# A change to a kernel

A Trainium2 kernel in raw Bass. Each change is traced through the code before it is run; then its result is given, and at the end why.

## The inputs

The reference program's inputs, by name, type and shape:

~~~text
L0_attn_x: float32 [2, 2048, 256]
L0_attn_Wq: float32 [2, 128, 256]
L0_attn_Wk: float32 [128, 256]
L0_attn_Wv: float32 [128, 256]
L0_attn_Wo: float32 [256, 256]
L0_ffn_Wg: float32 [256, 8]
L0_ffn_bg: float32 [8]
L0_ffn_Wt: float32 [256, 1]
L0_ffn_bt: float32 [1]
L0_ffn_W1: float32 [8, 256, 1024]
L0_ffn_b1: float32 [8, 1024]
L0_ffn_W2: float32 [8, 1024, 256]
L0_ffn_b2: float32 [8, 256]
L0_c: float32 [2, 256]
L0_wmod: float32 [256, 1536]
~~~

## The kernel

This version passes the check below. Parts that the changes do not touch are left out, as marked.

~~~python
from contextlib import ExitStack
import concourse.bass as bass
from concourse import mybir
F32 = mybir.dt.float32
F32R = mybir.dt.float32r
ALU = mybir.AluOpType
ACT = mybir.ActivationFunctionType
AX_X = mybir.AxisListType.X
P = 128
B, T, D = 2, 2048, 256
HS, NH = 128, 2
E, FF = 8, 1024
KD = D // P
NT = T // P
TILES = B * NT
FT = FF // P
UNIT = 4
UTOK = UNIT * P
UNITS = TILES // UNIT
QKV = (NH + 2) * HS
ROT = (NH + 1) * HS
SCALE = float(HS) ** -0.5
EPS = 1e-5
XS = 6
NG = E + 1
MAX_THRESHOLD = 0.125
def groups_of(t):
    return (t + 2) // 2
def blocks_of(t, g):
    return range(2 * g, min(2 * g + 2, t + 1))
def step_stages(s):
    ok = lambda t: 0 <= t < NT
    pv = []
    if ok(s - 1):
        n = groups_of(s - 1)
        pv = [("T", s - 1, 0)]
        for g in range(1, n):
            pv.append(("T", s - 1, g))
            pv.append(("PV", s - 1, g - 1))
        pv.append(("PV", s - 1, n - 1))
    half = max(3, (len(pv) // 4) * 2 + 1)
    stages = [("normT", s)] * (ok(s + 2) or ok(s - 3))
    stages += pv[:1]
    stages += [("O", s - 2)] * ok(s - 2)
    stages += [("scores", s, 0)] * ok(s)
    stages += pv[1:2]
    stages += [("softmax", s, 0)] * ok(s)
    stages += [("qkv", s + 1)] * ok(s + 1)
    stages += [("gate", s - 3)] * ok(s - 3)
    stages += [("hT", s + 2)] * ok(s + 2)
    stages += pv[2:half]
    stages += [("h2", s - 3)] * ok(s - 3)
    stages += [("rope", s + 1)] * ok(s + 1)
    stages += [("Y", s - 2)] * ok(s - 2)
    stages += [("norm", s)] * (ok(s + 3) or ok(s - 2))
    stages += [("scores", s, 1)] * ok(s)
    stages += pv[half:half + 4]
    stages += [("softmax", s, 1)] * ok(s)
    stages += [("rotT", s + 1)] * ok(s + 1)
    stages += pv[half + 4:]
    stages += [("xn", s)] * (ok(s + 3) or ok(s - 2))
    return [(*stage, 0)[:3] for stage in stages]
PLAN = [stage for s in range(-3, NT + 3) for stage in step_stages(s)]
def count_stages():
    at, total = {}, {}
    for kind, t, g in PLAN:
        total[kind] = total.get(kind, 0) + 1
        at[kind, t, g] = total[kind]
    return at, total
AT, TOTAL = count_stages()
def turns(kinds, banks):
    bank, before, last = {}, {}, [None] * banks
    for n, stage in enumerate(stage for stage in PLAN if stage[0] in kinds):
        bank[stage], before[stage] = n % banks, last[n % banks]
        last[n % banks] = stage
    return bank, before
T_BANK, T_BEFORE = turns(("T", "normT"), 2)
_, M_BEFORE = turns(("qkv", "Y", "rotT"), 1)
def adaln_block(nc, x, wqkvT, woT, wgt, bgt, w1, b1, w2, b2, c, wmod, cos, sin, ident, mask, lo_rows, out):
    xf = x.rearrange("b (t p) d -> p (b t) d", p=P)
    of = out.rearrange("b (t p) d -> p (b t) d", p=P)
    x1_dram = nc.dram_tensor("x1_scratch", [P, TILES, D], F32).ap()
    outer = ExitStack()
    with outer:
        def sem(name):
            return outer.enter_context(nc.semaphore(name))
        def psum(name, shape):
            return outer.enter_context(nc.psum_tensor(name, shape, F32))
        def keep(name, shape, dt=F32):
            return outer.enter_context(nc.sbuf_tensor(name, shape, dt))
        score_ps = psum("score_ps", [P, 4, 512])
        tr_ps = psum("tr_ps", [P, 2, 512])
        o_ps = psum("o_ps", [P, 512])
        m_ps = psum("m_ps", [P, 512])
        h2_hi = keep("h2_hi", [P, KD, TILES * P], F32R)
        h2_lo = keep("h2_lo", [P, KD, TILES * P], F32R)
        w1_raw = keep("w1_raw", [P, KD, FF])
        ident_sb = keep("ident_sb", [P, P])
        logits = keep("logits", [P, TILES, NG])
        gates = keep("gates", [P, TILES, E])
        gb_rows = keep("gb_rows", [P, B, D])
        b1_cols = keep("b1_cols", [P, E * FT])
        s_ld = [sem(f"s_ld{i}") for i in range(14)]
        (l_ident, l_c, l_wmod, l_wqkv, l_wo, l_cos, l_sin, l_mask, l_wgt, l_bgt, l_b1, l_w1, l_b2, l_lor) = s_ld
        s_x = [sem(f"s_x{i}") for i in range(XS)]
        s_st = [sem(f"s_st{i}") for i in range(2)]
        s_pre_e = sem("s_pre_e")
        s_pre_a = sem("s_pre_a")
        s_pre_d = sem("s_pre_d")
        s_pre_p = sem("s_pre_p")
        s_batch = sem("s_batch")
        pe_scores, pe_T, pe_PV = sem("pe_scores"), sem("pe_T"), sem("pe_PV")
        pe_qkv, pe_rotT, pe_Y, pe_gate = sem("pe_qkv"), sem("pe_rotT"), sem("pe_Y"), sem("pe_gate")
        pe_normT = sem("pe_normT")
        act_exp, act_T, act_O = sem("act_exp"), sem("act_T"), sem("act_O")
        act_hT, act_qkv, act_V = sem("act_hT"), sem("act_qkv"), sem("act_V")
        act_rot, act_h2, act_ln, act_rstd = sem("act_rot"), sem("act_h2"), sem("act_ln"), sem("act_rstd")
        dve_max, dve_negmax = sem("dve_max"), sem("dve_negmax")
        dve_T, dve_O, dve_rot = sem("dve_T"), sem("dve_O"), sem("dve_rot")
        dve_logits, act_hf = sem("dve_logits"), sem("act_hf")
        dve_recip, dve_y0, dve_x1 = sem("dve_recip"), sem("dve_y0"), sem("dve_x1")
        dve_stats, dve_norm = sem("dve_stats"), sem("dve_norm")
        pool_sin, dve_even = sem("pool_sin"), sem("dve_even")
        pool_cos, dve_odd = sem("pool_cos"), sem("dve_odd")
        pool_hT, pool_V, pool_h2 = sem("pool_hT"), sem("pool_V"), sem("pool_h2")
        pool_ln, dve_xn = sem("pool_ln"), sem("dve_xn")
        s_gate = sem("s_gate")
        s_gexp = sem("s_gexp")
        s_b2 = sem("s_b2")
        s_wst, s_wtr, s_wtc, s_init, s_acc = (sem("s_wst"), sem("s_wtr"), sem("s_wtc"),
                                              sem("s_init"), sem("s_acc"))
        s_first1, s_first2 = sem("s_first1"), sem("s_first2")
        l_w2 = sem("l_w2")
        split_chain, w_split = sem("split_chain"), sem("w_split")
        up_done, up_free, lo_done, h_free = sem("up_done"), sem("up_free"), sem("lo_done"), sem("h_free")
        g_done = sem("g_done")
        down_done, dve_first, dve_evict = sem("down_done"), sem("dve_first"), sem("dve_evict")
        act_evict, pool_first, pool_evict = sem("act_evict"), sem("pool_first"), sem("pool_evict")
        pool_scaled, pool_out = sem("pool_scaled"), sem("pool_out")
        l_x1 = [sem(f"l_x1_{i}") for i in range(2)]
        s_out = [sem(f"s_out{i}") for i in range(2)]
        def wait_alone(eng, *waits):
            waits = [(w, v if isinstance(v, int) else eng.to_reg(v)) for w, v in waits]
            eng.wait_ge(l_ident, 16)
            for w in waits:
                eng.wait_ge(*w)
        attention = ExitStack()
        with attention:
            def sb(name, shape, dt=F32):
                return attention.enter_context(nc.sbuf_tensor(name, shape, dt))
            k_hi, k_lo = sb("k_hi", [P, T], F32R), sb("k_lo", [P, T], F32R)
            v_hi, v_lo = sb("v_hi", [P, NT, HS], F32R), sb("v_lo", [P, NT, HS], F32R)
            probs = sb("probs", [P, 2, NH, T])
            wmod_raw = probs[:, 0, :, :].rearrange("p h t -> p (h t)")[:, 0:KD * 6 * D].rearrange(
                "p (k n) -> p k n", k=KD)
            wqkv_raw = probs[:, 1, 0, 0:KD * QKV].rearrange("p (k n) -> p k n", k=KD)
            s_rows = probs[:, 1, 1, 0:KD * B * P].rearrange("p (k b n) -> p k b n", k=KD, b=B)
            gates_raw = probs[:, 1, 1, 1024:2048].rearrange("p (b n) -> p b n", b=B)
            gates_abs = probs[:, 1, 0, 1024:2048].rearrange("p (b n) -> p b n", b=B)
            pT_hi, pT_lo = sb("pT_hi", [P, 2, 512], F32R), sb("pT_lo", [P, 2, 512], F32R)
            cos_sb, sin_sb = sb("cos_sb", [P, NT, HS // 2]), sb("sin_sb", [P, NT, HS // 2])
            wqkv_hi, wqkv_lo = sb("wqkv_hi", [P, KD, QKV], F32R), sb("wqkv_lo", [P, KD, QKV], F32R)
            wo_raw, wo_ga = sb("wo_raw", [P, NH, D]), sb("wo_ga", [P, NH, D])
            wo_hi, wo_lo = sb("wo_hi", [P, NH, D], F32R), sb("wo_lo", [P, NH, D], F32R)
            ga_rows = sb("ga_rows", [P, B, D])
            mask_raw, mask_r, ident_r = sb("mask_raw", [P, P]), sb("mask_r", [P, P], F32R), sb("ident_r", [P, P], F32R)
            wgt_sb = sb("wgt_sb", [P, KD, NG])
            c_cols = sb("c_cols", [P, KD, B])
            c_exp, c_sig, c_rec, s_cols = (sb(n, [P, KD, B]) for n in ("c_exp", "c_sig", "c_rec", "s_cols"))
            mod_cols = sb("mod_cols", [P, B, 4, KD])
            mod_b = sb("mod_b", [P, 4, KD])
            x_sb = sb("x_sb", [P, XS, D])
            x1_sb, y0_sb = sb("x1_sb", [P, 2, D]), sb("y0_sb", [P, D])
            xn = sb("xn", [P, 2, D])
            hf = sb("hf", [P, 2, KD, P])
            hT_hi, hT_lo = sb("hT_hi", [P, KD, P], F32R), sb("hT_lo", [P, KD, P], F32R)
            qkv = sb("qkv", [P, QKV])
            rot_c, rot_s, rot = sb("rot_c", [P, ROT]), sb("rot_s", [P, ROT]), sb("rot", [P, ROT])
            q_hi, q_lo = sb("q_hi", [P, 2, NH * P], F32R), sb("q_lo", [P, 2, NH * P], F32R)
            o_hi, o_lo = sb("o_hi", [P, NH * P], F32R), sb("o_lo", [P, NH * P], F32R)
            top, neg = sb("top", [P, 2]), sb("neg", [P, 2])
            sums, rsums = sb("sums", [P, 4, NH]), sb("rsums", [P, NH])
            stats, mv = sb("stats", [P, 2, 6]), sb("mv", [P, 2, 2])
            var_eps, ln_v, rs0, rs1, rs2, rs3, rstd = (sb(n, [P, 2]) for n in (
                "var_eps", "ln_v", "rs0", "rs1", "rs2", "rs3", "rstd"))
            ok = lambda t: 0 <= t < NT
            def done(sem_, b, kind, t, g=0, times=1, minus=0):
                return (sem_, b * (TOTAL[kind] * times) + AT[kind, t, g] * times - minus)
            def batch_end(eng, b):
                wait_alone(eng, (act_h2, b * NT + NT), (pool_h2, b * NT + NT), (dve_logits, b * NT + NT),
                           (s_st[0], b * (NT // 2 * 16) + NT // 2 * 16), (s_st[1], b * (NT // 2 * 16) + NT // 2 * 16))
            attention_block = ExitStack()
            block = attention_block.enter_context(nc.Block())
            @block.sync
            def _(sp):
                sp.dma_start(ident_sb[:], ident).then_inc(l_ident, 16)
                sp.dma_start(c_cols[:], c).then_inc(l_c, 16)
                sp.dma_start(wmod_raw, wmod.rearrange("(k p) n -> p k n", p=P)).then_inc(l_wmod, 16)
                sp.dma_start(wqkv_raw, wqkvT.rearrange("(k p) n -> p k n", p=P)).then_inc(l_wqkv, 16)
                sp.dma_start(wo_raw[:], woT.rearrange("(h p) n -> p h n", p=P)).then_inc(l_wo, 16)
                sp.dma_start(cos_sb[:], cos.rearrange("(t p) n -> p t n", p=P)).then_inc(l_cos, 16)
                sp.dma_start(sin_sb[:], sin.rearrange("(t p) n -> p t n", p=P)).then_inc(l_sin, 16)
                sp.dma_start(mask_raw[:], mask).then_inc(l_mask, 16)
                sp.dma_start(wgt_sb[:], wgt.rearrange("(k p) n -> p k n", p=P)).then_inc(l_wgt, 16)
                sp.dma_start(b1_cols[:], b1).then_inc(l_b1, 16)
                sp.dma_start(w1_raw[:], w1[0].rearrange("(k p) n -> p k n", p=P)).then_inc(l_w1, 16)
                with sp.Fori(0, B) as b:
                    for t in range(NT + XS):
                        if t >= XS:
                            sp.wait_ge(*done(dve_x1, b, "Y", t - XS))
                            sp.dma_start(x1_dram[:, bass.ds(b * NT + (t - XS), 1), :],
                                         x1_sb[:, (t - XS) % 2:(t - XS) % 2 + 1, :]).then_inc(s_st[t % 2], 16)
                        if t < NT:
                            sp.dma_start(x_sb[:, t % XS:t % XS + 1, :],
                                         xf[:, bass.ds(b * NT + t, 1), :]).then_inc(s_x[t % XS], 16)
                    batch_end(sp, b)
            def x_loaded(b, t):
                per = len(range(t % XS, NT, XS))
                return s_x[t % XS], b * (per * 16) + (t // XS + 1) * 16
            @block.tensor
            def _(pe):
                pe.wait_ge(l_wmod, 16)
                pe.wait_ge(s_pre_d, 4)
                for m, part in enumerate((1, 0, 4, 3)):
                    for j in range(KD):
                        for k in range(KD):
                            last = nc.tensor.matmul(m_ps[:, (m * KD + j) * B:(m * KD + j + 1) * B],
                                                    wmod_raw[:, k, part * D + j * P:part * D + (j + 1) * P],
                                                    s_cols[:, k, :], start=(k == 0), stop=(k == KD - 1))
                last.then_inc(s_pre_e, 1)
                for b in range(B):
                    for n, part in enumerate((2, 5)):
                        for k in range(KD):
                            last = nc.tensor.matmul(score_ps[:, b, n * D:(n + 1) * D], s_rows[:, k, b, :],
                                                    wmod_raw[:, k, part * D:(part + 1) * D],
                                                    start=(k == 0), stop=(k == KD - 1))
                last.then_inc(s_pre_e, 1)
                pe.wait_ge(s_pre_p, 2)
                pe.wait_ge(l_wgt, 16)
                def m_bank_free(b, stage):
                    was = M_BEFORE[stage]
                    if was:
                        reader = {"qkv": act_V, "Y": dve_x1, "rotT": dve_rot}[was[0]]
                        pe.wait_ge(*done(reader, b, *was))
                def t_bank_free(b, stage):
                    was = T_BEFORE[stage]
                    if was:
                        pe.wait_ge(*done(dve_T if was[0] == "T" else act_hf, b, *was))
                with pe.Fori(0, B) as b:
                    pe.wait_ge(s_batch, b * 4 + 4)
                    for stage in PLAN:
                        kind, t, g = stage
                        if kind == "scores":
                            if g == 0:
                                pe.wait_ge(*done(act_rot, b, "rotT", t, 0, 2))
                                pe.wait_ge(*done(dve_rot, b, "rotT", t))
                            if (t, g) != (0, 0):
                                pe.wait_ge(*done(act_exp, b, "softmax", *((t, 0) if g else (t - 1, 1))))
                            L = (t + 1) * P
                            q1, q2 = (q[:, t % 2, g * P:(g + 1) * P] for q in (q_hi, q_lo))
                            for c0 in range(0, L, 512):
                                w = min(512, L - c0)
                                o = score_ps[:, c0 // 512, 0:w]
                                diag = c0 + w == L
                                nc.tensor.matmul(o, q1, k_hi[:, c0:c0 + w], start=True, stop=False)
                                nc.tensor.matmul(o, q1, k_lo[:, c0:c0 + w], start=False, stop=False)
                                last = nc.tensor.matmul(o, q2, k_hi[:, c0:c0 + w], start=False, stop=not diag)
                                if diag:
                                    last = nc.tensor.matmul(score_ps[:, c0 // 512, w - P:w], ident_r[:],
                                                            mask_r[:], start=False, stop=True)
                            last.then_inc(pe_scores, 1)
                        elif kind == "T":
                            if g == 0:
                                pe.wait_ge(*done(act_exp, b, "softmax", t, 1))
                            t_bank_free(b, stage)
                            for j in blocks_of(t, g):
                                for h in range(NH):
                                    c0 = ((j % 2) * NH + h) * P
                                    last = nc.tensor.transpose(tr_ps[:, T_BANK[stage], c0:c0 + P],
                                                               probs[:, t % 2, h, j * P:(j + 1) * P], ident_sb[:])
                            last.then_inc(pe_T, 1)
                        elif kind == "PV":
                            slot = AT["T", t, g] % 2
                            pe.wait_ge(*done(dve_T, b, "T", t, g))
                            if g == 0:
                                if t > 0:
                                    pe.wait_ge(*done(dve_O, b, "O", t - 1))
                                if ok(t - 2):
                                    pe.wait_ge(*done(dve_logits, b, "gate", t - 2))
                                pe.wait_ge(*done(act_V, b, "qkv", t))
                                pe.wait_ge(*done(pool_V, b, "qkv", t))
                            o = o_ps[:, 0:NH * P]
                            for j in blocks_of(t, g):
                                r = slice((j % 2) * NH * P, (j % 2 + 1) * NH * P)
                                nc.tensor.matmul(o, v_hi[:, j, :], pT_hi[:, slot, r], start=(j == 0), stop=False)
                                nc.tensor.matmul(o, v_hi[:, j, :], pT_lo[:, slot, r], start=False, stop=False)
                                last = nc.tensor.matmul(o, v_lo[:, j, :], pT_hi[:, slot, r], start=False,
                                                        stop=(j == t))
                            last.then_inc(pe_PV, 1)
                        elif kind == "gate":
                            if ok(t + 1):
                                pe.wait_ge(*done(dve_O, b, "O", t + 1))
                            pe.wait_ge(*done(act_hf, b, "normT", t + 3))
                            for k in range(KD):
                                last = nc.tensor.matmul(o_ps[:, NH * P:NH * P + NG], hf[:, 1, k, :],
                                                        wgt_sb[:, k, :], start=(k == 0), stop=(k == KD - 1))
                            last.then_inc(pe_gate, 1)
                        elif kind == "qkv":
                            pe.wait_ge(*done(act_hT, b, "hT", t))
                            pe.wait_ge(*done(pool_hT, b, "hT", t))
                            m_bank_free(b, stage)
                            n = 0
                            for k in range(KD):
                                for a, w in ((hT_hi, wqkv_hi), (hT_hi, wqkv_lo), (hT_lo, wqkv_hi)):
                                    last = nc.tensor.matmul(m_ps[:], a[:, k, :], w[:, k, :], start=(n == 0),
                                                            stop=(n == 3 * KD - 1))
                                    n += 1
                            last.then_inc(pe_qkv, 1)
                        elif kind == "Y":
                            pe.wait_ge(*done(dve_O, b, "O", t))
                            m_bank_free(b, stage)
                            for h in range(NH):
                                for n, (a, w) in enumerate(((o_hi, wo_hi), (o_hi, wo_lo), (o_lo, wo_hi))):
                                    last = nc.tensor.matmul(m_ps[:, h * D:(h + 1) * D], a[:, h * P:(h + 1) * P],
                                                            w[:, h, :], start=(n == 0), stop=(n == 2))
                            last.then_inc(pe_Y, 1)
                        elif kind == "rotT":
                            pe.wait_ge(*done(dve_even, b, "rope", t))
                            pe.wait_ge(*done(dve_odd, b, "rope", t))
                            m_bank_free(b, stage)
                            for h in range(NH + 1):
                                last = nc.tensor.transpose(m_ps[:, h * P:(h + 1) * P], rot[:, h * P:(h + 1) * P],
                                                           ident_sb[:])
                            last.then_inc(pe_rotT, 1)
                        elif kind == "normT":
                            pe.wait_ge(*done(dve_xn, b, "xn", t - 1))
                            t_bank_free(b, stage)
                            for i, tile in enumerate((t + 2, t - 3)):
                                if ok(tile):
                                    for k in range(KD):
                                        c0 = (i * KD + k) * P
                                        last = nc.tensor.transpose(tr_ps[:, T_BANK[stage], c0:c0 + P],
                                                                   xn[:, i, k * P:(k + 1) * P], ident_sb[:])
                            last.then_inc(pe_normT, 1)
                    batch_end(pe, b)
            @block.scalar
            def _(act):
                act.preload_act_table_set("natural_log_exp_and_others")
                act.wait_ge(l_c, 16)
                nc.scalar.activation(c_exp[:], c_cols[:], ACT.Exp, scale=-1.0).then_inc(s_pre_a, 1)
                with act.Fori(0, B) as b:
                    for kind, t, g in PLAN:
                        if kind == "softmax":
                            act.wait_ge(*done(dve_negmax, b, "softmax", t, g))
                            if ok(t - 2):
                                act.wait_ge(*done(pe_PV, b, "PV", t - 2, groups_of(t - 2) - 1))
                            elif t == 0 and g == 0:
                                act.wait_ge(s_batch, b * 4 + 4)
                            L = (t + 1) * P
                            nc.scalar.activation(probs[:, t % 2, g, 0:L],
                                                 score_ps[:].rearrange("p c n -> p (c n)")[:, 0:L], ACT.Exp,
                                                 bias=neg[:, g:g + 1], scale=SCALE,
                                                 accum_out=sums[:, t % 4, g:g + 1]).then_inc(act_exp, 1)
                        elif kind == "T":
                            n = len(blocks_of(t, g)) * NH * P
                            slot = AT["T", t, g] % 2
                            act.wait_ge(*done(pe_T, b, "T", t, g))
                            before = AT["T", t, g] - 2
                            if before >= 1:
                                act.wait_ge(pe_PV, b * TOTAL["PV"] + before)
                            nc.scalar.activation(pT_hi[:, slot, 0:n], tr_ps[:, T_BANK[kind, t, g], 0:n],
                                                 ACT.Copy).then_inc(act_T, 1)
                        elif kind == "O":
                            act.wait_ge(*done(pe_PV, b, "PV", t, groups_of(t) - 1))
                            if t > 0:
                                act.wait_ge(*done(pe_Y, b, "Y", t - 1))
                            nc.scalar.activation(o_hi[:], o_ps[:, 0:NH * P], ACT.Copy).then_inc(act_O, 1)
                        elif kind == "hT":
                            act.wait_ge(*done(act_hf, b, "normT", t - 2))
                            if t > 0:
                                act.wait_ge(*done(pe_qkv, b, "qkv", t - 1))
                            nc.scalar.activation(hT_hi[:], hf[:, 0, :, :], ACT.Copy).then_inc(act_hT, 1)
                        elif kind == "qkv":
                            act.wait_ge(*done(pe_qkv, b, "qkv", t))
                            if t > 0:
                                act.wait_ge(*done(pool_cos, b, "rope", t - 1))
                                act.wait_ge(*done(pool_sin, b, "rope", t - 1))
                                act.wait_ge(*done(pool_V, b, "qkv", t - 1))
                            nc.scalar.activation(qkv[:], m_ps[:], ACT.Copy).then_inc(act_qkv, 1)
                            nc.scalar.activation(v_hi[:, t, :], m_ps[:, ROT:QKV], ACT.Copy).then_inc(act_V, 1)
                        elif kind == "norm":
                            act.wait_ge(*done(pool_ln, b, "norm", t, 0, 5, 4))
                            nc.scalar.activation(ln_v[:], var_eps[:], ACT.Ln).then_inc(act_ln, 1)
                            act.wait_ge(*done(act_ln, b, "norm", t))
                            nc.scalar.activation(rs0[:], ln_v[:], ACT.Exp, scale=-0.5).then_inc(act_rstd, 1)
                        elif kind == "rotT":
                            act.wait_ge(*done(pe_rotT, b, "rotT", t))
                            if ok(t - 2):
                                act.wait_ge(*done(pe_scores, b, "scores", t - 2, 1))
                            nc.scalar.activation(q_hi[:, t % 2, :], m_ps[:, 0:NH * P],
                                                 ACT.Copy).then_inc(act_rot, 1)
                            nc.scalar.activation(k_hi[:, t * P:(t + 1) * P], m_ps[:, NH * P:ROT],
                                                 ACT.Copy).then_inc(act_rot, 1)
                        elif kind == "normT":
                            act.wait_ge(*done(pe_normT, b, "normT", t))
                            if ok(t + 1):
                                act.wait_ge(*done(pool_hT, b, "hT", t + 1))
                            if ok(t - 4):
                                act.wait_ge(*done(pool_h2, b, "h2", t - 4))
                                act.wait_ge(*done(pe_gate, b, "gate", t - 4))
                            if t == -2:
                                act.wait_ge(s_batch, b * 4 + 4)
                            for i, tile in enumerate((t + 2, t - 3)):
                                if ok(tile):
                                    for k in range(KD):
                                        c0 = (i * KD + k) * P
                                        last = nc.scalar.activation(
                                            hf[:, i, k, :], tr_ps[:, T_BANK[kind, t, g], c0:c0 + P], ACT.Identity,
                                            scale=mod_b[:, 2 * i, k:k + 1], bias=mod_b[:, 2 * i + 1, k:k + 1])
                            last.then_inc(act_hf, 1)
                        elif kind == "h2":
                            wait_alone(act, done(act_hf, b, "normT", t + 3))
                            nc.scalar.activation(h2_hi[:, :, bass.ds(b * T + t * P, P)], hf[:, 1, :, :],
                                                 ACT.Copy).then_inc(act_h2, 1)
                    batch_end(act, b)
            @block.vector
            def _(dve):
                made = [0]
                def step(ins):
                    made[0] += 1
                    ins.then_inc(s_pre_d, 1)
                    dve.wait_ge(s_pre_d, made[0])
                dve.wait_ge(s_pre_a, 1)
                step(nc.vector.tensor_scalar_add(c_sig[:], c_exp[:], 1.0))
                step(nc.vector.reciprocal(c_rec[:], c_sig[:]))
                step(nc.vector.tensor_tensor(s_cols[:], c_cols[:], c_rec[:], ALU.mult))
                step(nc.vector.tensor_copy(s_rows, s_cols[:].unsqueeze(3).broadcast_to([P, KD, B, P])))
                dve.wait_ge(l_ident, 16)
                step(nc.vector.tensor_copy(ident_r[:], ident_sb[:]))
                dve.wait_ge(l_mask, 16)
                step(nc.vector.tensor_copy(mask_r[:], mask_raw[:]))
                step(nc.vector.memset(mv[:], 0.0))
                dve.wait_ge(s_pre_e, 1)
                step(nc.vector.tensor_copy(mod_cols[:].rearrange("p b m j -> p (m j) b"),
                                           m_ps[:, 0:4 * KD * B].rearrange("p (n b) -> p n b", b=B)))
                step(nc.vector.tensor_scalar_add(mod_cols[:, :, 0, :], mod_cols[:, :, 0, :], 1.0))
                step(nc.vector.tensor_scalar_add(mod_cols[:, :, 2, :], mod_cols[:, :, 2, :], 1.0))
# ... lines 448 to 457 left out
                with dve.Fori(0, B) as b:
# ... lines 459 to 468 left out
                    for kind, t, g in PLAN:
                        if kind == "softmax":
                            dve.wait_ge(*done(pe_scores, b, "scores", t, g))
                            L = (t + 1) * P
                            nc.vector.reduce_max(top[:, g:g + 1],
# ... lines 474 to 476 left out
                            nc.vector.tensor_scalar(neg[:, g:g + 1], top[:, g:g + 1], -SCALE, None,
                                                    ALU.mult).then_inc(dve_negmax, 1)
                        elif kind == "T":
                            n = len(blocks_of(t, g)) * NH * P
                            slot = AT["T", t, g] % 2
                            dve.wait_ge(*done(act_T, b, "T", t, g))
                            nc.vector.tensor_tensor(pT_lo[:, slot, 0:n], tr_ps[:, T_BANK[kind, t, g], 0:n],
                                                    pT_hi[:, slot, 0:n].bitcast(F32),
                                                    ALU.subtract).then_inc(dve_T, 1)
                        elif kind == "O":
                            dve.wait_ge(*done(act_O, b, "O", t))
                            nc.vector.tensor_tensor(o_lo[:], o_ps[:, 0:NH * P], o_hi[:].bitcast(F32),
                                                    ALU.subtract).then_inc(dve_O, 1)
                        elif kind == "gate":
                            dve.wait_ge(*done(pe_gate, b, "gate", t))
                            nc.vector.tensor_copy(logits[:, bass.ds(b * NT + t, 1), :],
                                                  o_ps[:, NH * P:NH * P + NG].unsqueeze(1)).then_inc(dve_logits, 1)
                        elif kind == "rope":
                            turned = lambda a, eo: a[:, 0:ROT].rearrange("p (h e i) -> p h e i", e=2,
                                                                         i=HS // 2)[:, :, eo, :]
# ... lines 497 to 502 left out
                            nc.vector.tensor_tensor(turned(rot, 1), turned(rot_c, 1), turned(rot_s, 0),
                                                    ALU.add).then_inc(dve_odd, 1)
                        elif kind == "rotT":
                            dve.wait_ge(*done(act_rot, b, "rotT", t, 0, 2))
                            nc.vector.tensor_tensor(q_lo[:, t % 2, :], m_ps[:, 0:NH * P],
                                                    q_hi[:, t % 2, :].bitcast(F32), ALU.subtract)
                            nc.vector.tensor_tensor(k_lo[:, t * P:(t + 1) * P], m_ps[:, NH * P:ROT],
                                                    k_hi[:, t * P:(t + 1) * P].bitcast(F32),
                                                    ALU.subtract).then_inc(dve_rot, 1)
                        elif kind == "Y":
                            if t > 0:
                                dve.wait_ge(*done(dve_x1, b, "Y", t - 1))
# ... lines 515 to 520 left out
                            if t >= 2:
                                dve.wait_ge(*done(dve_xn, b, "xn", t))
                                dve.wait_ge(s_st[t % 2], b * (NT // 2 * 16) + t // 2 * 16)
                            nc.vector.scalar_tensor_tensor(x1_sb[:, t % 2, :], m_ps[:, D:2 * D], rsums[:, 1:2],
                                                           y0_sb[:], ALU.mult, ALU.add).then_inc(dve_x1, 1)
                        elif kind == "norm":
                            s = t
                            if s > -3:
                                dve.wait_ge(*done(dve_xn, b, "xn", s - 1))
                            if ok(s + 3):
                                dve.wait_ge(*x_loaded(b, s + 3))
# ... lines 532 to 535 left out
                            last.then_inc(dve_stats, 1)
                            wait_alone(dve, done(dve_stats, b, "norm", s))
                            for i, tile in enumerate((s + 3, s - 2)):
                                if ok(tile):
                                    last = nc.vector.bn_aggr(mv[:, i, :], stats[:, i, :])
                            last.then_inc(dve_norm, 1)
                        elif kind == "xn":
                            dve.wait_ge(*done(pool_ln, b, "norm", t, 0, 5))
                            if t > -3:
                                dve.wait_ge(*done(pe_normT, b, "normT", t))
                            if ok(t + 3):
                                last = nc.vector.tensor_scalar(xn[:, 0, :], x_sb[:, (t + 3) % XS, :], mv[:, 0, 0:1],
                                                               rstd[:, 0:1], ALU.subtract, ALU.mult)
                            if ok(t - 2):
                                last = nc.vector.tensor_scalar(xn[:, 1, :], x1_sb[:, t % 2, :], mv[:, 1, 0:1],
                                                               rstd[:, 1:2], ALU.subtract, ALU.mult)
                            last.then_inc(dve_xn, 1)
                    batch_end(dve, b)
            @block.gpsimd
            def _(pool):
# ... lines 556 to 563 left out
                with pool.Fori(0, B) as b:
                    for kind, t, g in PLAN:
                        if kind == "hT":
                            pool.wait_ge(*done(act_hT, b, "hT", t))
                            nc.gpsimd.tensor_tensor(hT_lo[:], hf[:, 0, :, :], hT_hi[:].bitcast(F32),
                                                    ALU.subtract).then_inc(pool_hT, 1)
                        elif kind == "qkv":
                            pool.wait_ge(*done(act_V, b, "qkv", t))
                            nc.gpsimd.tensor_tensor(v_lo[:, t, :], qkv[:, ROT:QKV], v_hi[:, t, :].bitcast(F32),
                                                    ALU.subtract).then_inc(pool_V, 1)
                        elif kind == "rope":
                            half = lambda a: a[:, 0:ROT].rearrange("p (n i) -> p n i", i=HS // 2)
                            if t > 0:
                                pool.wait_ge(*done(dve_odd, b, "rope", t - 1))
                            for to, table, made in ((rot_c, cos_sb, pool_cos), (rot_s, sin_sb, pool_sin)):
                                nc.gpsimd.tensor_tensor(half(to), half(qkv),
                                                        table[:, t:t + 1, :].broadcast_to(
                                                            [P, 2 * (NH + 1), HS // 2]),
                                                        ALU.mult).then_inc(made, 1)
                        elif kind == "norm":
                            chain = lambda n: pool.wait_ge(*done(pool_ln, b, "norm", t, 0, 5, 5 - n))
                            chain_alone = lambda n: wait_alone(pool, done(pool_ln, b, "norm", t, 0, 5, 5 - n))
                            wait_alone(pool, done(dve_norm, b, "norm", t))
                            nc.gpsimd.tensor_scalar(var_eps[:], mv[:, :, 1], EPS, None, ALU.add).then_inc(pool_ln, 1)
                            pool.wait_ge(*done(act_rstd, b, "norm", t))
                            nc.gpsimd.tensor_tensor(rs1[:], rs0[:], rs0[:], ALU.mult).then_inc(pool_ln, 1)
                            chain(2)
# ... lines 591 to 594 left out
                            if t > -3:
                                pool.wait_ge(*done(dve_xn, b, "xn", t - 1))
                            nc.gpsimd.tensor_tensor(rstd[:], rs0[:], rs3[:], ALU.mult).then_inc(pool_ln, 1)
                        elif kind == "h2":
                            wait_alone(pool, done(act_h2, b, "h2", t))
                            tok = bass.ds(b * T + t * P, P)
                            nc.gpsimd.tensor_tensor(h2_lo[:, :, tok], hf[:, 1, :, :], h2_hi[:, :, tok].bitcast(F32),
# ... lines 602 to 605 left out
        with mixture:
            def mx(name, shape, dt=F32, ctx=mixture):
                return ctx.enter_context(nc.sbuf_tensor(name, shape, dt))
# ... lines 609 to 645 left out
                    def _(pool):
                        nc.gpsimd.memset(b2_raw[:], 0.0).then_inc(s_b2, 1)
                        pool.wait_ge(l_w2, 16)
                        nc.gpsimd.tensor_copy(w2_both[0][:, :, 0, :], w2_raw[:]).then_inc(s_first2, 1)
                        pool.wait_ge(s_first2, 1)
                        nc.gpsimd.tensor_tensor(w2_both[0][:, :, 1, :], w2_raw[:],
                                                w2_both[0][:, :, 0, :].bitcast(F32),
                                                ALU.subtract).then_inc(s_first2, 1)
                    @block.scalar
                    def _(act):
                        act.wait_ge(l_w1, 16)
                        nc.scalar.activation(w1_hi[0][:], w1_raw[:], ACT.Copy).then_inc(s_first1, 1)
                        act.wait_ge(s_gate, 3)
                        nc.scalar.activation(ge1[:], ge0[:], ACT.Exp).then_inc(s_gexp, 1)
                        nc.scalar.activation(gt[1][:], logits[:, :, E], ACT.Exp, scale=-1.0).then_inc(s_gexp, 1)
                        for q in range(UNITS):
                            act.wait_ge(s_wtr, q + 1)
                            if q:
                                act.wait_ge(s_init, q)
                            nc.scalar.activation(w_T[:], tr_ps[:, 0, 0:P], ACT.Copy).then_inc(s_wtc, 1)
# ... lines 666 to 668 left out
                        def step(ins):
                            made[0] += 1
                            ins.then_inc(s_gate, 1)
                            dve.wait_ge(s_gate, made[0])
# ... lines 673 to 736 left out
            def experts(eng, unit):
                def expert(e, par, last):
                    with eng.Fori(0, UNITS - 1) as t:
                        unit(e, par, t, (e, par, t + 1), last)
                    unit(e, par, UNITS - 1, None if last else (e + 1, 1 - par, 0), last)
                with eng.Fori(0, E // 2 - 1) as pair:
                    expert(pair * 2, 0, False)
                    expert(pair * 2 + 1, 1, False)
                expert(E - 2, 0, False)
                expert(E - 1, 1, True)
            def hidden(e, t, f):
                return e * (UNITS * FT) + t * FT + f
            AHEAD = 2
            def gate_of(e, t, j):
                return gates[:].rearrange("p t e -> p (t e)")[:, bass.ds(t * (UNIT * E) + (j * E + e), 1)]
            def wait_slot(eng, e, t, f):
                u = e * UNITS + t
                if f >= 4:
                    wait_alone(eng, (h_free, u * (FT - 1) + (f - 4) + 1 + 3))
                elif f == 3:
                    wait_alone(eng, (down_done, u * UNIT + 1))
                else:
                    wait_alone(eng, (h_free, u * (FT - 1) + f + 1))
            with nc.Block() as block:
# ... lines 761 to 781 left out
                def _(pe):
                    pe.sem_inc(h_free, 3)
                    pe.sem_inc(down_done, 1)
                    def up(e, par, t, f):
                        n = hidden(e, t, f)
                        pe.wait_ge(up_free, n + 1)
                        tok = bass.ds(t * UTOK, UTOK)
                        i = 0
                        for k in range(KD):
                            for w, h in ((w1_hi, h2_hi), (w1_hi, h2_lo), (w1_lo, h2_hi)):
                                last = nc.tensor.matmul(up_ps[f % 4], w[par][:, k, f * P:(f + 1) * P], h[:, k, tok],
                                                        start=(i == 0), stop=(i == 3 * KD - 1))
                                i += 1
                        last.then_inc(up_done, 1)
# ... lines 796 to 812 left out
                    def unit(e, par, t, following, last):
                        for f in range(FT):
                            if f + AHEAD < FT:
                                up(e, par, t, f + AHEAD)
                            elif following:
                                if following[1] != par and f + AHEAD == FT:
                                    pe.wait_ge(w_split, (e + 1) * (2 * UNITS))
                                up(*following, f + AHEAD - FT)
                            down(e, par, t, f)
# ... lines 822 to 828 left out
                    def gelu(e, par, t, f):
                        n = hidden(e, t, f)
                        wait_alone(act, (up_done, n + 1), (lo_done, n + 1))
                        bias = b1_cols[:, bass.ds(e * FT + f, 1)]
                        nc.scalar.activation(g_sb[:, f % 2, :], up_ps[f % 4], ACT.Gelu_apprx_tanh,
                                             bias=bias).then_inc(g_done, 1)
                        wait_slot(act, e, t, f)
                        nc.scalar.activation(h_hi[:, f % 4, :], up_ps[f % 4], ACT.Gelu_apprx_tanh,
                                             bias=bias).then_inc(up_free, 1)
                    def unit(e, par, t, following, last):
                        for f in range(AHEAD, FT):
                            gelu(e, par, t, f)
                        if following:
                            for f in range(AHEAD):
                                gelu(*following, f)
                        u = e * UNITS + t
                        for j in (2, 3):
                            wait_alone(act, (down_done, u * UNIT + j + 2), (pool_evict, 2 * u + j - 1))
                            nc.scalar.activation(y_sb[:, j - 2, :], down_ps[j], ACT.Copy,
                                                 scale=gate_of(e, t, j)).then_inc(act_evict, 1)
# ... lines 849 to 855 left out
                    def low(e, par, t, f):
                        n = hidden(e, t, f)
                        dve.wait_ge(g_done, n + 1)
                        dve.wait_ge(up_free, n + 4 + 1)
                        nc.vector.tensor_tensor(h_lo[:, f % 4, :], g_sb[:, f % 2, :], h_hi[:, f % 4, :].bitcast(F32),
                                                ALU.subtract).then_inc(lo_done, 1)
# ... lines 862 to 882 left out
                def _(pool):
                    pool.sem_inc(pool_evict, 2)
                    def add(e, t):
                        u = e * UNITS + t
                        tile = lambda j: acc[:, bass.ds(t * UNIT + j, 1), :]
                        for n, sem_, before in ((0, pool_first, act_evict), (1, pool_evict, pool_first)):
                            for j in (2, 3):
                                wait_alone(pool, (before, 2 * u + j - 1 + (2 if n == 0 else 0)))
                                nc.gpsimd.tensor_tensor(tile(j), tile(j),
                                                        y_sb[:, j - 2:j - 1, n * D:(n + 1) * D],
                                                        ALU.add).then_inc(sem_, 1)
# ... lines 894 to 907 left out
                    def expert(e, par):
                        wait_alone(pool, (down_done, e * (UNITS * UNIT) + 1), (l_w1, e * 16 + 32), (l_w2, e * 16 + 32))
                        with pool.Fori(0, UNITS) as t:
                            split(e, par, t)
                            add(e, t)
# ... lines 913 to 916 left out
                    for b in range(B):
                        with pool.Fori(0, UNITS // B // 2) as half:
                            for i in range(2):
                                t = half * 2 + (b * (UNITS // B) + i)
                                add(E - 1, t)
                                u = (E - 1) * UNITS + t
                                wait_alone(pool, (dve_evict, 2 * u + 2 + 2), (pool_evict, 2 * u + 2 + 2))
                                unit_acc = acc[:, bass.ds(t * UNIT, UNIT), :]
                                nc.gpsimd.tensor_tensor(unit_acc, unit_acc,
                                                        gb_rows[:, b:b + 1, :].broadcast_to([P, UNIT, D]),
                                                        ALU.mult).then_inc(pool_scaled, 1)
                                wait_alone(pool, (pool_scaled, t + 1), (l_x1[i], half * 16 + (b * (UNITS // B // 2) + 1) * 16))
                                nc.gpsimd.tensor_tensor(unit_acc, unit_acc, slabs[i],
                                                        ALU.add).then_inc(pool_out, 1)
def kernel(L0_attn_x, L0_attn_Wq, L0_attn_Wk, L0_attn_Wv, L0_attn_Wo, L0_ffn_Wg, L0_ffn_bg, L0_ffn_Wt, L0_ffn_bt,
# ... lines 932 to 935 left out
    A = np.asarray
# ... lines 937 to 963 left out
    args = [nc.dram_tensor(n, a.shape, mybir.dt.from_np(a.dtype), kind="ExternalInput").ap()
            for n, a in arrays.items()]
    args.append(nc.dram_tensor("out_dram", (B, T, D), F32, kind="ExternalOutput").ap())
# ... lines 967 to 970 left out
~~~

## The check

Each version is built for the chip and then run in the instruction-level simulator with its race detector on. The run must end, and the outputs must be finite and agree with the reference within bounds. A version can fail by a data race, a semaphore race, a deadlock, NaN or inf, wrong values, a read of memory that it has not written, or a refusal by the build. The simulator fills memory that was never written with NaN and refuses most reads of bytes that still belong to an earlier tile.

## Change 1, to the kernel above

~~~diff
--- before.py
+++ after.py
@@ -39,28 +39,29 @@
             pv.append(("PV", s - 1, g - 1))
         pv.append(("PV", s - 1, n - 1))
     half = max(3, (len(pv) // 4) * 2 + 1)
-    stages = [("normT", s)] * (ok(s + 2) or ok(s - 3))
-    stages += pv[:1]
+    stages = pv[:1]
+    stages += [("scores", s, 0)] * ok(s)
     stages += [("O", s - 2)] * ok(s - 2)
-    stages += [("scores", s, 0)] * ok(s)
+    stages += [("gate", s - 4)] * ok(s - 4)
     stages += pv[1:2]
     stages += [("softmax", s, 0)] * ok(s)
+    stages += [("Y", s - 2)] * ok(s - 2)
+    stages += pv[2:3]
     stages += [("qkv", s + 1)] * ok(s + 1)
-    stages += [("gate", s - 3)] * ok(s - 3)
-    stages += [("hT", s + 2)] * ok(s + 2)
-    stages += pv[2:half]
-    stages += [("h2", s - 3)] * ok(s - 3)
+    stages += [("norm", s)] * (ok(s + 3) or ok(s - 2))
+    stages += pv[3:half]
     stages += [("rope", s + 1)] * ok(s + 1)
-    stages += [("Y", s - 2)] * ok(s - 2)
-    stages += [("norm", s)] * (ok(s + 3) or ok(s - 2))
     stages += [("scores", s, 1)] * ok(s)
+    stages += [("normT", s)] * (ok(s + 2) or ok(s - 3))
     stages += pv[half:half + 4]
     stages += [("softmax", s, 1)] * ok(s)
+    stages += [("hT", s + 2)] * ok(s + 2)
+    stages += [("h2", s - 3)] * ok(s - 3)
+    stages += [("xn", s)] * (ok(s + 3) or ok(s - 2))
     stages += [("rotT", s + 1)] * ok(s + 1)
     stages += pv[half + 4:]
-    stages += [("xn", s)] * (ok(s + 3) or ok(s - 2))
     return [(*stage, 0)[:3] for stage in stages]
-PLAN = [stage for s in range(-3, NT + 3) for stage in step_stages(s)]
+PLAN = [stage for s in range(-3, NT + 4) for stage in step_stages(s)]
 def count_stages():
     at, total = {}, {}
     for kind, t, g in PLAN:
@@ -285,8 +286,8 @@
                             if g == 0:
                                 if t > 0:
                                     pe.wait_ge(*done(dve_O, b, "O", t - 1))
-                                if ok(t - 2):
-                                    pe.wait_ge(*done(dve_logits, b, "gate", t - 2))
+                                if ok(t - 3):
+                                    pe.wait_ge(*done(dve_logits, b, "gate", t - 3))
                                 pe.wait_ge(*done(act_V, b, "qkv", t))
                                 pe.wait_ge(*done(pool_V, b, "qkv", t))
                             o = o_ps[:, 0:NH * P]
@@ -298,8 +299,8 @@
                                                         stop=(j == t))
                             last.then_inc(pe_PV, 1)
                         elif kind == "gate":
-                            if ok(t + 1):
-                                pe.wait_ge(*done(dve_O, b, "O", t + 1))
+                            if ok(t + 2):
+                                pe.wait_ge(*done(dve_O, b, "O", t + 2))
                             pe.wait_ge(*done(act_hf, b, "normT", t + 3))
                             for k in range(KD):
                                 last = nc.tensor.matmul(o_ps[:, NH * P:NH * P + NG], hf[:, 1, k, :],
~~~

### Trace

1. Hunks in diff order.
 - `step_stages`: the order inside a step becomes T(s-1,0), scores(s,0), O(s-2), gate(s-4), pv[1], softmax 0, Y(s-2), pv[2], qkv(s+1), norm(s), pv[3:half], rope, scores 1, normT(s), four pv, softmax 1, hT(s+2), h2(s-3), xn(s), rotT(s+1), remaining pv. Gate moves one step later. This touches `tr_ps`, `m_ps`, `o_ps`, `hf` and `xn`.
 - `PLAN`: one more step, s = 19.
 - PV wait: `dve_logits` of gate t-3 instead of t-2.
 - Gate wait: `dve_O` of O t+2 instead of t+1.

2. Does any stage wait on one later in PLAN? In step s, normT(s) needs xn(s-1) from the step before. The DVE's xn(s) needs `pe_normT` of normT(s), which is earlier in the same step. hT(s+2) needs normT(s) and qkv(s+1), both earlier. qkv(s+1) needs hT(s+1) from step s-1. ACT's normT(s) needs hT(s+1) and h2(s-4) from step s-1, and gate(s-4) from earlier in step s. norm(s) reads tile s-2 of `x1_sb`, and Y(s-2) comes first. In s = -3 only norm and xn exist; normT begins at -2. In s = 8 the order holds unchanged. The exchange inside norm (DVE, Pool, ACT, Pool) puts each wait against an earlier link of the chain. No cycle appears.

3. Shared banks `m_ps` and `tr_ps`. `M_BEFORE` is rebuilt by `turns` from PLAN, so the sequence is Y(s-2), qkv(s+1), rotT(s+1). Y waits for `dve_rot` of rotT(s), qkv for `dve_x1` of Y(s-2), and rotT for `act_V`. `T_BANK` and `T_BEFORE` are rebuilt likewise. The line `pe.wait_ge(*done(dve_T if was[0] == "T" else act_hf, b, *was))` names the last reader of each. Both banks stay guarded.

4. `hf` slot 1. ACT's normT(s) writes tile s-3 there, after `done(pe_gate, b, "gate", t - 4)` and `pool_h2` of t-4. Gate(s-4) precedes normT(s) in PE order, and waits for `act_hf` of normT(s-1), the writer of tile s-4. The slot therefore holds the right tile at each gate. `xn`: DVE overwrites it only after `pe_normT` of normT(t). That is guarded too.

5. `o_ps`, middle trip s = 8: ACT and DVE read O(6), and gate(4) waits for `dve_O` of O(6) before writing columns 256:265. DVE copies logits(4). PV(7,0) is pv[2] in this step and waits for `dve_logits` of gate 4 and `dve_O` of O(6). Next, gate(5) in s = 9 comes after PV(7,0), so logits(4) was read. First trip: s = 4, gate(0) waits for O(2), and PV(3,0) waits for gate 0 because `ok(t - 3)` first holds at t = 3. The middle and the start close on the edited PV wait.

6. Tail, where no PV follows. PV(15) runs in s = 16 and waits for logits(12), so gate(13) in s = 17 is safe against logits(12). Gate(13) waits for O(15). Gate(14) in s = 18 has `ok(16)` false and loses the `dve_O` wait; gate(15) in s = 19 likewise. Their only wait is `pe.wait_ge(*done(act_hf, b, "normT", t + 3))`. Can gate(14) overwrite columns 256:265 while DVE still copies logits(13)?
 Gate(14) waits for `act_hf` of normT(17). PE's normT(17) needs xn(16), which DVE issues before logits(13), so that route gives nothing. ACT's stream in s = 17 is O(15), norm(17), normT(17). Its norm(17) waits for `pool_ln`, Pool's first link waits for `dve_norm` of norm(17), and DVE issues norm(17) after logits(13) and Y(15). The Trainium skill describes VectorE and ScalarE queues as strict FIFO, so this chain puts the logits(13) copy before gate(14). This pair is ordered, by way of norm(17).

7. The same question for gate(15) against logits(14). Step 18 contains: no T or PV, no O (`ok(16)` false), gate(14), no Y, no norm (`ok(21)` and `ok(16)` are both false), normT(18) for tile 15, h2(15), no xn. Step 19 contains only gate(15).
 - DVE in step 18 does one thing: it waits for `pe_gate` of gate(14), then `nc.vector.tensor_copy(logits[...], o_ps[:, NH * P:NH * P + NG]...)` and increments `dve_logits`.
 - PE gate(15) waits for `act_hf` of normT(18) only.
 - PE normT(18) waits for `dve_xn` of xn(17), which DVE issues in step 17, before logits(14), and for its `tr_ps` bank. The last two in that rotation are normT(17) and a T(15,·) or normT of step 16, so `T_BEFORE` names a reader from before step 18.
 - ACT normT(18) waits for `pe_normT` 18, `pool_h2` of h2(14) and `pe_gate` of gate(14). The last says that the matmul finished, not that its result was copied. No norm(18) exists to supply the detour of step 6.
 - Pool's h2(14) waits for `act_h2`, from step 17, and Pool's last norm is norm(17); neither follows logits(14).

 So no wait between gate(14) and gate(15) names `dve_logits` or any DVE instruction issued after logits(14).

8. Could `batch_end` order them? `batch_end(pe, b)` does wait for `dve_logits` at b * 16 + 16, but after gate(15) has been issued. Hence PE's gate(15) writes, and DVE's logits(14) reads, the same columns 256:265 of the `o_ps` bank on all 128 partitions, unordered, in both trips of b. The PSUM page of the Trainium skill says that a TensorE write against a VectorE read of one bank and quadrant at once is a collision, which the hardware does not arbitrate.

9. Was the old order covered here? Gate(14) stood in s = 17, and gate(15) in s = 18 waited for normT(18), whose PE transpose waits for xn(17). DVE issued xn(17) at the end of s = 17, after logits(14). Moving gate a step later without moving normT loses exactly that link.

10. Remaining places. `probs` reuse still waits for PV(t-2). `x1_sb` reuse still waits for xn(t) and `s_st`. Stage counts in `TOTAL` stay at 16 per ordinary kind, gate(15) included through s = 19. The left-out DVE lines are not edited by this diff. No operand or shape changes, so nothing new for the build to refuse.

11. Weighing: no cycle, no missing write, no shape fault. In simulated time the copy of logits(14) probably ends before gate(15), since the transpose and ACT's pass over `hf` lie between, so values may well come out right. The missing order holds on every schedule, though, and the race detector looks for it. The forecast is a data race on the `o_ps` logit columns between PE's gate(15) and DVE's logits(14).

Verdict before the run: it fails with a data race (chance of passing: 8 in 100).

### Result

The version failed with a data race.

~~~text
PsumBankConflict: PSUM bank conflict (core 0): PE WRITE(o_ps) and the earlier DVE READ(o_ps) both use PSUM bank 6, partitions 0-31, and nothing orders them: the earlier instruction is DVE instruction #395 and engine PE is only synchronized with DVE instructions through #394.
Prior Instruction I-5020 : DVE TensorCopy out=[dt.float32@logits_set:R[DVE_tmp_5025][[288, 128], [1, 9]]] in=[dt.float32@o_ps_set+256:[[512, 128], [1, 9]]]  update:S[dve_logits]++1
Current Instruction I-2386 :  PE Matmult wait:S[act_hf]>=R[PE_tmp_2379] out=[dt.float32@o_ps_set+256:[[512, 128], [1, 9]]] in=[dt.float32@wgt_sb_set:[[18, 128], [1, 9]], dt.float32@hf_set+256:[[512, 128], [1, 128]]] start_tensor_calc=True stop_tensor_calc=False tile_size=(128, 128) tile_position=(0, 0) 
~~~

## Trying a fix

Steps 7 and 8 found this fault. PE write I-2386 is gate(15); DVE read I-5020 is the logits(14) copy, DVE #395, while PE knows only #394. The repair tried here makes PE wait for that copy's `dve_logits` once no `dve_O` wait remains.

~~~diff
--- before.py
+++ after.py
@@ -302,4 +302,6 @@
                             if ok(t + 2):
                                 pe.wait_ge(*done(dve_O, b, "O", t + 2))
+                            else:
+                                pe.wait_ge(*done(dve_logits, b, "gate", t - 1))
                             pe.wait_ge(*done(act_hf, b, "normT", t + 3))
                             for k in range(KD):
~~~

Gate(14) and gate(15) now wait for the copies of logits(13) and logits(14). Up to gate(13), the PV wait already puts the previous copy before the next gate. Each new wait names an earlier stage whose DVE work depends only on earlier PE stages, so no cycle arises, and the batch factor stays 16. The remaining risk is a second fault at a left-out line affected by the reordered plan, which seems small. Chance of passing: 88 in 100.

The patched version passed the check.

The pass confirms that ordering gate(15) after the logits(14) copy removes the reported conflict; the patched version was not run on a chip. The patch cures the fault and keeps the new stage order. For gate(14) the `else` wait adds a direct order beside the norm(17) route of step 6; no run tested that half alone. It gives up only the freedom of gate(15) to overtake the preceding copy; by step 6, gate(14) had no such freedom. No other printed place needs mending.

## Why change 1 failed

The rule comes from the message and the PSUM page of the Trainium skill: a TensorE write and a VectorE read in one bank and quadrant need an order. Before the change, xn(17) gave it, as step 9 says.

On a chip (not run) the overlap needs DVE's nine-column copy, released by `pe_gate` of gate(14), to last past PE's transposes of normT(18), which follow gate(14) in PE's stream, and past ACT's two activations, which wait for `pe_normT` as well as `pe_gate`. A collision is possible, but harm is not settled.

The trace in hindsight. Step 7 decided it: step 18 holds no norm, so nothing carries the logits(14) copy back to PE before gate(15). Step 9 rightly names what protected the old order.

Three wordings are false. Step 6: "loses the `dve_O` wait; gate(15) in s = 19 likewise"; gate(15) had none before either, as `ok(t + 1)` was false at 15. Step 6's list of ACT's stream in s = 17 leaves out h2(14), which follows normT(17) and does not alter the detour. Step 9's "without moving normT" is wrong as written: the diff moves normT(s) from the head of its step to after scores(s,1), but leaves it in step s, so the lost link is as step 9 gives it.

The runs fit the unordered pair. Step 11's guess that values may come out right stays open (not run).

To carry over. When a stage is moved later in a software pipeline, trace its last trips, where `ok(...)` guards drop waits and neighbouring stages vanish, and check that the previous reader of its PSUM bank and quadrant is still ordered before its write. A wait on that reader, or on something ordered after it, gives the order; a wait on the matmul that fed the reader does not.
